# A change to a kernel

A Trainium2 kernel in raw Bass. Each change is traced through the code before it is run; then its result is given, and at the end why.

## The inputs

From the reference program:

~~~python
kernel_name = 'mk_lm_tower_d1_tok_ids1024_r4_3a3f6a'
~~~

The reference program's inputs, by name, type and shape:

~~~text
x: int32 [4, 512]
L0_tok_W: float32 [50257, 256]
L0_attn_Wq: float32 [256, 256]
L0_attn_bq: float32 [256]
L0_attn_Wk: float32 [256, 256]
L0_attn_bk: float32 [256]
L0_attn_Wv: float32 [256, 256]
L0_attn_bv: float32 [256]
L0_attn_Wo: float32 [256, 256]
L0_attn_bo: float32 [256]
L0_ffn_W_qkv: float32 [256, 768]
L0_ffn_b_qkv: float32 [768]
L0_ffn_W_gate: float32 [256, 8]
L0_ffn_b_gate: float32 [8]
L0_ffn_W_experts: float32 [8, 256, 256]
L0_ffn_b_experts: float32 [8, 256]
~~~

## The kernel

This version passes the check below. Parts that the changes do not touch are left out, as marked.

~~~python
from contextlib import ExitStack
import numpy as np
import concourse.bass as bass
from concourse import mybir
F32 = mybir.dt.float32
BF16 = mybir.dt.bfloat16
I32 = mybir.dt.int32
U32 = mybir.dt.uint32
ALU = mybir.AluOpType
ACT = mybir.ActivationFunctionType
AX = mybir.AxisListType
P = 128
B = 4
T = 512
NT = T // P
D = 256
NC = D // P
H = 16
HD = D // H
G = 4
GH = H // G
E = 8
TOP_K = 2
PARTS = 3
Q_PART = [0, 0, 1, 1, 0, 2]
K_PART = [0, 1, 0, 1, 2, 0]
NB = len(Q_PART)
SHIFT_ROW = NB * HD
# ... lines 29 to 35 stand in the diff
TWO_ONES = float(np.array([0x3F803F80], np.uint32).view(np.float32)[0])
# ... lines 37 to 52 stand in the diff
        def sb(name, shape, dt=F32):
            return ctx.enter_context(nc.sbuf_tensor(name, shape, dt))
        def sem(name):
            return ctx.enter_context(nc.semaphore(name))
# ... lines 57 to 60 left out
        h2 = sb("h2", [P, NT, D])
        y = h2
        xn = [sb(f"xn{k}", [P, NT, D]) for k in (0, 1)]
        xT = [sb(f"xT{k}", [P, NC, T]) for k in (0, 1)]
        w_q = sb("w_q", [P, NC, D])
        w_k = sb("w_k", [P, NC, D])
        w_v = sb("w_v", [P, NC, D])
        w_o = sb("w_o", [P, NC, D])
        w_qkv = sb("w_qkv", [P, NC, 3 * D])
        w_gate = sb("w_gate", [P, NC, E])
        w_exp = sb("w_exp", [P, NC, E, D])
        qk_bias = [sb(f"qk_bias{k}", [P, 2, NC]) for k in (0, 1)]
        v_bias = [sb(f"v_bias{k}", [P, D]) for k in (0, 1)]
        o_bias = sb("o_bias", [P, D])
        gate_bias = sb("gate_bias", [P, E])
        exp_bias = sb("exp_bias", [E, D])
        parts = [sb(f"parts{k}", [P, 4, PARTS, T], BF16) for k in (0, 1)]
        rest = [sb(f"rest{k}", [P, 2, T]) for k in (0, 1)]
        QS = [sb(f"QS{k}", [P, H, T], BF16) for k in (0, 1)]
        KS = [sb(f"KS{k}", [P, H, T], BF16) for k in (0, 1)]
        VS = [sb(f"VS{k}", [P, NT, H, VW]) for k in (0, 1)]
        prob = sb("prob", [P, 2, GH, T])
        OT = sb("OT", [P, T])
        AO = xn[FULL]
        AOT = xT[FULL]
# ... lines 86 to 90 left out
        ident = sb("ident", [P, P])
# ... lines 92 to 94 left out
        stats = sb("stats", [P, NT, 6])
# ... lines 96 to 109 left out
        combT = prob[0:E, 1, 0, :]
        before = sb("before", [P, E, E])
        rank = sb("rank", [P, NT, E])
        comb = sb("comb", [P, NT, E])
        SC = [ctx.enter_context(nc.psum_tensor(f"SC{i}", [P, T], F32)) for i in (0, 1)]
        ST = ctx.enter_context(nc.psum_tensor("ST", [P, 4, T], F32))
        OB = ctx.enter_context(nc.psum_tensor("OB", [P, T], F32))
# ... lines 117 to 122 stand in the diff
        s_gather = sem("other_rows_gathered")
        s_w = sem("qkv_weights_loaded")
        s_w2 = sem("other_weights_loaded")
        s_const = sem("constants_set")
        s_zero = sem("zeros_set")
        s_ones = sem("ones_set")
        s_stats = both("stats")
# ... lines 130 to 133 left out
        s_xn = both("xn")
        s_xT_ps = both("xT_in_psum")
        s_xT = both("xT")
        s_qk_ps = both("qk_in_psum")
        s_part1 = both("part1")
        s_rest = both("rest")
        s_part2 = both("part2")
        s_part3 = both("part3")
        s_v_ps = both("v_in_psum")
        s_v = both("v")
# ... lines 144 to 150 left out
        s_shT = both("shiftT")
# ... lines 152 to 158 left out
        s_norm = both("group_normalised")
        s_hb = sem("bo_added")
        s_ao_ps = sem("AO_turned")
        s_ao = sem("AOT")
        s_wo_ps = sem("projected")
        s_h2 = sem("h2")
        s_gate_ps = sem("gate_in_psum")
        s_gs = sem("gate_steps")
        s_gexp = sem("gate_exp")
        s_comb = sem("comb")
        s_comb_ps = sem("comb_turned")
        s_combT = sem("combT")
        s_eb_ps = sem("expert_bias_in_psum")
        s_y0 = sem("y_begun")
        s_moe_ps = sem("expert_in_psum")
        s_moe = sem("expert_added")
        s_yadd = sem("attention_added")
        s_out = sem("output_written")
        GATE_STEPS = 9
# ... lines 178 to 241 left out
        def _(pool):
# ... lines 243 to 265 left out
            pool.affine_select(out=before[:, :, :], in_=before[:, :, :], compare_op=ALU.is_gt, fill=0.0,
                               base=0, pattern=[[1, E], [-1, E]], channel_multiplier=0).then_inc(s_const, 1)
# ... lines 268 to 274 left out
            def third_part(kind, b, i):
                pool.wait_ge(s_part2[kind], at(b, 4, i + 1))
                pool.tensor_tensor(parts[kind][:, i, 2, :], rest[kind][:, i % 2, :], parts[kind][:, i, 1, :],
                                   ALU.subtract).then_inc(s_part3[kind], 1)
            def add_bo(b):
                pool.wait_ge(s_xn[LOCAL], at(b, NT, NT))
                for t in range(NT):
                    pool.tensor_tensor(h[:, b * NT + t, :], h[:, b * NT + t, :], o_bias[:, :], ALU.add)\
                        .then_inc(s_hb, 1)
# ... lines 284 to 292 stand in the diff
                    add_bo(b + 1)
                for g in range(G):
                    pool.wait_ge(s_norm[FULL], at(b, G, g + 1))
                    pool.wait_ge(s_moe, at(b, NT * E, NT * E))
                    part = y[:, :, g * GH * HD:(g + 1) * GH * HD]
                    pool.tensor_tensor(part, part, AF[:, :, :], ALU.add).then_inc(s_yadd, 1)
# ... lines 299 to 304 left out
            add_bo(0)
            with pool.Fori(0, B - 1) as b:
                row(b, True)
# ... lines 308 to 326 stand in the diff
                    act.wait_ge(s_shrow[kind], at(b, 32 * G, 32 * g))
                act.copy(shiftT[kind][:, :], X_bf[0:2 * GH, 0:T]).then_inc(s_shT[kind], 1)
            def copy_OT(kind, b, g):
                act.wait_ge(s_pv[kind], at(b, UNITS, NT * (g + 1)))
                if g > 0:
                    act.wait_ge(s_OT_ps[kind], at(b, G, g))
                elif kind == FULL:
                    act.wait_ge(s_OT_ps[LOCAL], at(b, G, G))
                act.copy(OT[:, :], OB[:, :]).then_inc(s_OT[kind], 1)
            def exps(kind, b, u):
# ... lines 337 to 341 left out
                for e in range(EXPS[kind]):
                    n = EXPS[kind] * u + e
                    act.wait_ge(s_st_ps[kind], at(b, EXPS[kind] * UNITS, n + 1))
                    if kind == FULL:
                        dst, src = prob[:, slot, 2 * e:2 * e + 2, :], ST[:, 2 * e:2 * e + 2, :]
                    else:
                        w = 2 * P if u % NT < NT - 1 else P
                        dst, src = prob[:, slot, :, 0:w], ST_local[:, 4 * slot:4 * slot + 4, 0:w]
                    act.activation(dst, src, ACT.Exp, scale=SCALE).then_inc(s_prob[kind], 1)
# ... lines 351 to 386 stand in the diff
                row(b, True)
# ... lines 388 to 397 stand in the diff
                dve.tensor_tensor(mean[kind][:, :], mean_e, mean_o, ALU.add).then_inc(s_join[kind], 1)
                dve.tensor_tensor(var[kind][:, :], sq_e, sq_o, ALU.add).then_inc(s_join[kind], 1)
                dve.wait_ge(s_join[kind], at(b, 4, 3))
                dve.scalar_tensor_tensor(out=apart[:, :], in0=apart[:, :], scalar=0.25, in1=apart[:, :],
                                         op0=ALU.mult, op1=ALU.mult).then_inc(s_join[kind], 1)
                dve.tensor_scalar(mean[kind][:, :], mean[kind][:, :], 0.5, None, ALU.mult).then_inc(s_mv[kind], 1)
                dve.wait_ge(s_join[kind], at(b, 4, 4))
                dve.scalar_tensor_tensor(out=var[kind][:, :], in0=var[kind][:, :], scalar=1.0 / D, in1=apart[:, :],
                                         op0=ALU.mult, op1=ALU.add).then_inc(s_mv[kind], 1)
            def norm_apply(kind, b):
                dve.wait_ge(s_rstd[kind], at(b, 1, 1))
                for t in range(NT):
# ... lines 410 to 432 stand in the diff
                dve.wait_ge(s_sc_ps[kind], at(b, n * H, k + 1))
                if kind == FULL:
                    dve.tensor_reduce(neg_max[FULL][:, i, head:head + 1], SC[k % 2][:, :], AX.X, ALU.max,
                                      negate=True).then_inc(s_max[kind], 1)
                else:
                    dve.tensor_reduce(neg_max[LOCAL][:, 2 * i:2 * i + 2, head],
                                      SC[k % 2][:, :].rearrange("p (w k) -> p w k", w=2), AX.X, ALU.max,
                                      negate=True).then_inc(s_max[kind], 1)
                if (k + 1) % (n * GH) == 0:
                    g = head // GH
                    own = neg_max[kind][:, :, g * GH:(g + 1) * GH]
                    dve.wait_ge(s_max[kind], at(b, n * H, k + 1))
                    if g > 0:
                        dve.wait_ge(s_shT_ps[kind], at(b, G, g))
                    dve.tensor_copy(shift[kind][:, :, 0:GH], own).then_inc(s_sh1[kind], 1)
                    dve.wait_ge(s_sh1[kind], at(b, G, g + 1))
                    dve.tensor_tensor(shift[kind][:, :, GH:2 * GH], own, shift[kind][:, :, 0:GH], ALU.subtract)\
                        .then_inc(s_sh[kind], 1)
            def normalise(kind, b, g):
                dve.wait_ge(s_OT_ps[kind], at(b, G, g + 1))
                o = X[:, :].rearrange("p (t i v) -> p t i v", t=NT, i=GH)
                dve.reciprocal(rden[:, :, :], o[:, :, :, HD]).then_inc(s_rden[kind], 1)
                dve.wait_ge(s_rden[kind], at(b, G, g + 1))
                if kind == FULL and g > 0:
                    dve.wait_ge(s_yadd, at(b, G, g))
                dst = AF[:, :, :] if kind == FULL else AO[:, :, g * GH * HD:(g + 1) * GH * HD]
                for t in range(NT):
                    last = dve.tensor_tensor(dst[:, t, :].rearrange("p (i d) -> p i d", i=GH), o[:, t, :, 0:HD],
                                             rden[:, t, :].unsqueeze(2).to_broadcast([P, GH, HD]), ALU.mult)
# ... lines 462 to 486 stand in the diff
                by_e = gexp[:, :, :].unsqueeze(3).to_broadcast([P, NT, E, E])
                by_j = gexp[:, :, :].unsqueeze(2).to_broadcast([P, NT, E, E])
                dve.tensor_tensor(above[:, :, :, :], by_j, by_e, ALU.is_gt)
                step(dve.tensor_tensor(equal[:, :, :, :], by_j, by_e, ALU.is_equal), 5)
                step(dve.tensor_tensor(equal[:, :, :, :], equal[:, :, :, :],
                                       before[:, :, :].unsqueeze(1).to_broadcast([P, NT, E, E]), ALU.mult), 6)
                step(dve.tensor_tensor(above[:, :, :, :], above[:, :, :, :], equal[:, :, :, :], ALU.add), 7)
                step(dve.tensor_reduce(rank[:, :, :], above[:, :, :, :], AX.X, ALU.add), 8)
                step(dve.scalar_tensor_tensor(out=rank[:, :, :], in0=rank[:, :, :], scalar=TOP_K - 0.5,
# ... lines 496 to 518 stand in the diff
                    leave_rest(LOCAL, b + 1, 0)
                    leave_rest(LOCAL, b + 1, 1)
                dve.wait_ge(s_hb, at(b, NT, NT))
                dve.wait_ge(s_out, at(b, 16, 1))
# ... lines 523 to 562 stand in the diff
            with dve.Fori(0, B - 1) as b:
                row(b, True)
            row(B - 1, False)
# ... lines 566 to 598 stand in the diff
                if k >= 2:
# ... lines 600 to 606 stand in the diff
                bank = SC[k % 2]
                if kind == FULL:
                    pe.matmul(bank[:, :], QS[FULL][0:SHIFT_ROW, head, i * P:(i + 1) * P], KS[FULL][0:SHIFT_ROW, head, :],
                              start=True, stop=True).then_inc(s_sc_ps[FULL], 1)
                    return
                for w in (2 * i, 2 * i + 1):
# ... lines 613 to 623 left out
                    mm = pe.matmul(bank[:, o + P:o + 2 * P], ident_bf[:, :], mask_q[:, :], start=False,
                                   stop=(w % 2 == 1), skip_group_check=True)
                mm.then_inc(s_sc_ps[LOCAL], 1)
            def turn_shift(kind, b, g):
                pe.wait_ge(s_sh[kind], at(b, G, g + 1))
                for t in range(NT):
                    mm = pe.transpose(X_bf[0:2 * GH, t * P:(t + 1) * P], shift[kind][:, t, :], ident_bf[:, :])
                mm.then_inc(s_shT_ps[kind], 1)
            def scores(kind, b, u, e):
# ... lines 633 to 636 left out
                if kind == FULL:
# ... lines 638 to 641 left out
                    for i in (2 * e, 2 * e + 1):
                        head = g * GH + i
                        mm = pe.matmul(ST[:, i, :], KS[FULL][0:KROWS, head, keys], QS[FULL][0:KROWS, head, :],
# ... lines 645 to 650 left out
                for i in range(GH):
                    head = g * GH + i
                    bank = ST_local[:, 4 * (u % 2) + i, :]
                    pe.matmul(bank[:, 0:w], KS[LOCAL][0:KROWS, head, keys], QS[LOCAL][0:KROWS, head, kt * P:kt * P + w],
                              start=(i % 2 == 0), stop=False, skip_group_check=True)
                    mm = pe.matmul(bank[:, 0:P], ident_bf[:, :], mask_k[:, :], start=False, stop=(i % 2 == 1),
                                   skip_group_check=True)
                mm.then_inc(s_st_ps[LOCAL], 1)
            def times_v(kind, b, u, half=0):
# ... lines 660 to 663 left out
                if kt == 0:
                    if g > 0:
                        pe.wait_ge(s_OT[kind], at(b, G, g))
                    elif kind == FULL:
                        pe.wait_ge(s_y0, at(b, 2, 1))
# ... lines 669 to 671 left out
                for i in range(GH):
                    mm = pe.matmul(OB[VW * i:VW * (i + 1), columns], VS[kind][:, kt, g * GH + i, :],
                                   prob[:, u % 2, i, source], start=(kt == 0 and half == 0),
                                   stop=(kt == NT - 1), skip_group_check=True)
                if kind == LOCAL or half == 1:
                    mm.then_inc(s_pv[kind], 1)
            def turn_O(kind, b, g):
                pe.wait_ge(s_OT[kind], at(b, G, g + 1))
                for t in range(NT):
                    mm = pe.transpose(X[:, t * P:(t + 1) * P], OT[:, t * P:(t + 1) * P], ident[:, :])
                mm.then_inc(s_OT_ps[kind], 1)
            def slots(kind, b, more):
# ... lines 684 to 707 stand in the diff
                        row_scores(*step)
                    if u > 0 and kind == FULL:
# ... lines 710 to 808 stand in the diff
_INS = ['x', 'L0_tok_W', 'L0_attn_Wq', 'L0_attn_bq', 'L0_attn_Wk', 'L0_attn_bk', 'L0_attn_Wv', 'L0_attn_bv',
        'L0_attn_Wo', 'L0_attn_bo', 'L0_ffn_W_qkv', 'L0_ffn_b_qkv', 'L0_ffn_W_gate', 'L0_ffn_b_gate',
        'L0_ffn_W_experts', 'L0_ffn_b_experts']
# ... lines 812 to 827 left out
~~~

## The check

Each version is built for the chip and then run in the instruction-level simulator with its race detector on. The run must end, and the outputs must be finite and agree with the reference within bounds. A version can fail by a data race, a semaphore race, a deadlock, NaN or inf, wrong values, a read of memory that it has not written, or a refusal by the build. The simulator fills memory that was never written with NaN and refuses most reads of bytes that still belong to an earlier tile.

## Change 1, to the kernel above

~~~diff
--- before.py
+++ after.py
@@ -29,7 +29,7 @@
 KROWS = SHIFT_ROW + 2
 VW = 32
 UNITS = G * NT
-LEAD = 7
+LEAD = (7, 6)
 EPS = 1e-5
 NEG = -1.0e38
 SCALE = float(HD) ** -0.5
@@ -37,16 +37,21 @@
 LOCAL, FULL = 0, 1
 SMAX_TILES = (2, 4)
 EXPS = (1, 2)
-BEHIND = [0] * NT + [2, 2, 3] * 4
+PAIRS = NT * E // 4
+BESIDE = [0, 0, 0, 0, 4, 6, 6, 6, 2]
+BIAS_PAIR = 2
+FIRST_SHIFT = 2
 def at(b, per_batch, k):
     return b * per_batch + k
-def qk_bank(kind, i):
-    return (i + 2) % 4 if kind == LOCAL else i
+def expert_bank(s):
+    return 2 * (s // E) + s % 2, s % E // 2, (s + 2) % 4
 def ahead_of(kind, b, u, more):
-    if u + LEAD < H:
-        return [(kind, b, SMAX_TILES[kind] * (u + LEAD) + i) for i in range(SMAX_TILES[kind])]
+    head = u + LEAD[kind]
+    if head < H:
+        return [(kind, b, SMAX_TILES[kind] * head + i) for i in range(SMAX_TILES[kind])]
     if kind == FULL and more:
-        return [(LOCAL, b + 1, SMAX_TILES[LOCAL] * (u + LEAD - H) + i) for i in range(SMAX_TILES[LOCAL])]
+        first, end = (-(-SMAX_TILES[LOCAL] * LEAD[LOCAL] * (head - H + j) // LEAD[FULL]) for j in (0, 1))
+        return [(LOCAL, b + 1, k) for k in range(first, end)]
     return []
 def tower(nc, x, tok_w, wq, bq, wk, bk, wv, bv, wo, bo, wqkv, bqkv, wg, bg, wexp, bexp, out):
     with ExitStack() as ctx:
@@ -117,6 +122,8 @@
         X = ctx.enter_context(nc.psum_tensor("X", [P, T], F32))
         X_bf = X[:, :].bitcast(BF16)
         ST_local = ST[:, :, :].rearrange("p a (i w) -> p (a i) w", i=2)
+        xT_bank = [[SC[0][:, :], SC[1][:, :]], [ST[:, 0, :], ST[:, 1, :]]]
+        qk_bank = [[SC[0][:, :], SC[1][:, :], ST[:, 2, :], ST[:, 3, :]], [ST[:, i, :] for i in (2, 3, 0, 1)]]
         scratch = [nc.dram_tensor(f"scratch{k}", [4, P, PARTS, T], BF16).ap() for k in (0, 1)]
         s_ids = sem("ids_loaded")
         s_first = sem("first_rows_gathered")
@@ -284,9 +291,12 @@
             def row(b, more):
                 if more:
                     inv_std(LOCAL, b + 1)
-                    for i in range(4):
+                    for i in (0, 1):
                         third_part(LOCAL, b + 1, i)
                 inv_std(FULL, b)
+                if more:
+                    for i in (2, 3):
+                        third_part(LOCAL, b + 1, i)
                 for i in range(4):
                     third_part(FULL, b, i)
                 if more:
@@ -308,19 +318,16 @@
             row(B - 1, False)
         @block.scalar
         def _(act):
-            def turn_x(kind, b):
-                for c in range(NC):
-                    act.wait_ge(s_xT_ps[kind], at(b, NC, c + 1))
-                    act.copy(xT[kind][:, c, :], (ST[:, c, :] if kind == LOCAL else SC[c][:, :]))\
-                        .then_inc(s_xT[kind], 1)
-            def two_parts(kind, b, m):
-                for i in (2 * m, 2 * m + 1):
-                    act.wait_ge(s_qk_ps[kind], at(b, 4, i + 1))
-                    act.activation(parts[kind][:, i, 0, :], ST[:, qk_bank(kind, i), :], ACT.Identity,
-                                   bias=qk_bias[kind][:, i % 2, m:m + 1]).then_inc(s_part1[kind], 1)
-                for i in (2 * m, 2 * m + 1):
-                    act.wait_ge(s_rest[kind], at(b, 4, i + 1))
-                    act.copy(parts[kind][:, i, 1, :], rest[kind][:, i % 2, :]).then_inc(s_part2[kind], 1)
+            def first_part(kind, b, i):
+                act.wait_ge(s_qk_ps[kind], at(b, 4, i + 1))
+                act.activation(parts[kind][:, i, 0, :], qk_bank[kind][i], ACT.Identity,
+                               bias=qk_bias[kind][:, i % 2, i // 2:i // 2 + 1]).then_inc(s_part1[kind], 1)
+            def second_part(kind, b, i):
+                act.wait_ge(s_rest[kind], at(b, 4, i + 1))
+                act.copy(parts[kind][:, i, 1, :], rest[kind][:, i % 2, :]).then_inc(s_part2[kind], 1)
+            def copy_AO(b, c):
+                act.wait_ge(s_ao_ps, at(b, NC, c + 1))
+                act.copy(AOT[:, c, :], ST[:, c, :]).then_inc(s_ao, 1)
             def copy_shift(kind, b, g):
                 act.wait_ge(s_shT_ps[kind], at(b, G, g + 1))
                 if g > 0:
@@ -351,36 +358,48 @@
             def slots(kind, b, more):
                 for u in range(UNITS):
                     exps(kind, b, u)
-                    if u % 4 == 1 and u < 12:
+                    if u % 4 == 1 + kind and u < 12:
                         copy_shift(kind, b, u // 4 + 1)
-                    if u == 13 and kind == FULL and more:
+                    if u == 14 and kind == FULL and more:
                         copy_shift(LOCAL, b + 1, 0)
                     if u % 4 == 0 and u > 0:
                         copy_OT(kind, b, u // 4 - 1)
                 copy_OT(kind, b, G - 1)
             def row(b, more):
                 slots(LOCAL, b, more)
-                if more:
-                    turn_x(LOCAL, b + 1)
-                    two_parts(LOCAL, b + 1, 0)
+                copy_AO(b, 0)
+                if more:
+                    first_part(LOCAL, b + 1, 0)
+                    first_part(LOCAL, b + 1, 1)
+                copy_AO(b, 1)
+                if more:
+                    second_part(LOCAL, b + 1, 0)
+                    second_part(LOCAL, b + 1, 1)
+                    first_part(LOCAL, b + 1, 2)
+                    first_part(LOCAL, b + 1, 3)
                 for c in range(NC):
-                    act.wait_ge(s_ao_ps, at(b, NC, c + 1))
-                    act.copy(AOT[:, c, :], SC[c][:, :]).then_inc(s_ao, 1)
-                if more:
-                    two_parts(LOCAL, b + 1, 1)
-                turn_x(FULL, b)
-                for m in range(NC):
-                    two_parts(FULL, b, m)
+                    act.wait_ge(s_xT_ps[FULL], at(b, NC, c + 1))
+                    act.copy(xT[FULL][:, c, :], xT_bank[FULL][c]).then_inc(s_xT[FULL], 1)
+                if more:
+                    second_part(LOCAL, b + 1, 2)
+                    second_part(LOCAL, b + 1, 3)
                 act.wait_ge(s_gs, at(b, GATE_STEPS, 3))
                 act.activation(gexp[:, :, :], logit[:, :, :], ACT.Exp).then_inc(s_gexp, 1)
+                for m in range(NC):
+                    first_part(FULL, b, 2 * m)
+                    first_part(FULL, b, 2 * m + 1)
+                    second_part(FULL, b, 2 * m)
+                    second_part(FULL, b, 2 * m + 1)
                 act.wait_ge(s_comb_ps, at(b, 1, 1))
                 act.copy(combT[:, :], X[0:E, :]).then_inc(s_combT, 1)
                 copy_shift(FULL, b, 0)
                 slots(FULL, b, more)
             act.wait_ge(s_w, 16 * QK_LOADS)
-            turn_x(LOCAL, 0)
             for m in range(NC):
-                two_parts(LOCAL, 0, m)
+                first_part(LOCAL, 0, 2 * m)
+                first_part(LOCAL, 0, 2 * m + 1)
+                second_part(LOCAL, 0, 2 * m)
+                second_part(LOCAL, 0, 2 * m + 1)
             copy_shift(LOCAL, 0, 0)
             act.wait_ge(s_w2, 16 * OTHER_LOADS)
             with act.Fori(0, B - 1) as b:
@@ -388,10 +407,10 @@
             row(B - 1, False)
         @block.vector
         def _(dve):
-            def norm_stats(kind, b):
-                for t in range(NT):
-                    src = h[:, b * NT + t, :] if kind == LOCAL else h2[:, t, :]
-                    dve.bn_stats(stats[:, t, :], src).then_inc(s_stats[kind], 1)
+            def row_stats(kind, b, t):
+                src = h[:, b * NT + t, :] if kind == LOCAL else h2[:, t, :]
+                dve.bn_stats(stats[:, t, :], src).then_inc(s_stats[kind], 1)
+            def mean_var(kind, b):
                 dve.wait_ge(s_stats[kind], at(b, NT, NT))
                 mean_e, sq_e, mean_o, sq_o = (stats[:, :, j] for j in (1, 2, 4, 5))
                 dve.tensor_tensor(apart[:, :], mean_e, mean_o, ALU.subtract).then_inc(s_join[kind], 1)
@@ -410,23 +429,24 @@
                     src = h[:, b * NT + t, :] if kind == LOCAL else h2[:, t, :]
                     dve.tensor_scalar(xn[kind][:, t, :], src, mean[kind][:, t:t + 1], rstd[kind][:, t:t + 1],
                                       ALU.subtract, ALU.mult).then_inc(s_xn[kind], 1)
-            def leave_rest(kind, b, m):
-                for i in (2 * m, 2 * m + 1):
-                    dve.wait_ge(s_part1[kind], at(b, 4, i + 1))
-                    if m > 0:
-                        dve.wait_ge(s_part3[kind], at(b, 4, i - 1))
-                    dve.scalar_tensor_tensor(out=rest[kind][:, i % 2, :], in0=ST[:, qk_bank(kind, i), :],
-                                             scalar=qk_bias[kind][:, i % 2, m:m + 1],
-                                             in1=parts[kind][:, i, 0, :], op0=ALU.add, op1=ALU.subtract)\
-                        .then_inc(s_rest[kind], 1)
-            def store_v(kind, b):
-                for j in range(2):
-                    dve.wait_ge(s_v_ps[kind], at(b, 2, j + 1))
-                    src = ST[:, 2 + j, :] if kind == LOCAL else SC[j][:, :]
-                    dve.tensor_tensor(VS[kind][:, 2 * j:2 * j + 2, :, 0:HD],
-                                      src.rearrange("p (t n d) -> p t n d", t=2, n=H),
-                                      v_bias[kind][:, :].rearrange("p (o n d) -> p o n d", o=1, n=H)
-                                      .to_broadcast([P, 2, H, HD]), ALU.add).then_inc(s_v[kind], 1)
+            def copy_x(b):
+                for c in range(NC):
+                    dve.wait_ge(s_xT_ps[LOCAL], at(b, NC, c + 1))
+                    dve.tensor_copy(xT[LOCAL][:, c, :], xT_bank[LOCAL][c]).then_inc(s_xT[LOCAL], 1)
+            def leave_rest(kind, b, i):
+                dve.wait_ge(s_part1[kind], at(b, 4, i + 1))
+                if i >= 2:
+                    dve.wait_ge(s_part3[kind], at(b, 4, i - 1))
+                dve.scalar_tensor_tensor(out=rest[kind][:, i % 2, :], in0=qk_bank[kind][i],
+                                         scalar=qk_bias[kind][:, i % 2, i // 2:i // 2 + 1],
+                                         in1=parts[kind][:, i, 0, :], op0=ALU.add, op1=ALU.subtract)\
+                    .then_inc(s_rest[kind], 1)
+            def store_v(kind, b, j):
+                dve.wait_ge(s_v_ps[kind], at(b, 2, j + 1))
+                dve.tensor_tensor(VS[kind][:, 2 * j:2 * j + 2, :, 0:HD],
+                                  SC[j][:, :].rearrange("p (t n d) -> p t n d", t=2, n=H),
+                                  v_bias[kind][:, :].rearrange("p (o n d) -> p o n d", o=1, n=H)
+                                  .to_broadcast([P, 2, H, HD]), ALU.add).then_inc(s_v[kind], 1)
             def maxima(kind, b, k):
                 n = SMAX_TILES[kind]
                 head, i = k // n, k % n
@@ -462,25 +482,35 @@
                 last.then_inc(s_norm[kind], 1)
             def slots(kind, b, more):
                 for u in range(UNITS):
-                    if u % 4 == 2 and u >= 6:
-                        normalise(kind, b, u // 4 - 1)
+                    if u % 4 == 2 - 2 * kind and u >= 6:
+                        normalise(kind, b, u // 4 - 1 - kind)
                     for step in ahead_of(kind, b, u, more):
                         maxima(*step)
                     if kind == LOCAL and more and u == 9:
-                        norm_stats(LOCAL, b + 1)
-                    if kind == LOCAL and more and u == 12:
+                        for t in range(NT):
+                            row_stats(LOCAL, b + 1, t)
+                        mean_var(LOCAL, b + 1)
+                    if kind == LOCAL and more and u == 11:
                         norm_apply(LOCAL, b + 1)
-                normalise(kind, b, G - 1)
-            def gate(b):
+                    if kind == LOCAL and more and u == 13:
+                        copy_x(b + 1)
+                for g in range(G - 1 - kind, G):
+                    normalise(kind, b, g)
+            def gate_step(b, ins, k):
+                ins.then_inc(s_gs, 1)
+                dve.wait_ge(s_gs, at(b, GATE_STEPS, k))
+            def gate_logits(b):
                 def step(ins, k):
-                    ins.then_inc(s_gs, 1)
-                    dve.wait_ge(s_gs, at(b, GATE_STEPS, k))
+                    gate_step(b, ins, k)
                 dve.wait_ge(s_gate_ps, at(b, 1, 1))
                 step(dve.tensor_tensor(logit[:, :, :], X[:, 0:NT * E].rearrange("p (t e) -> p t e", t=NT),
                                        gate_bias[:, :].unsqueeze(1).to_broadcast([P, NT, E]), ALU.add), 1)
                 step(dve.tensor_reduce(neg_top[:, :], logit[:, :, :], AX.X, ALU.max, negate=True), 2)
                 step(dve.tensor_tensor(logit[:, :, :], logit[:, :, :],
                                        neg_top[:, :].unsqueeze(2).to_broadcast([P, NT, E]), ALU.add), 3)
+            def gate_weights(b):
+                def step(ins, k):
+                    gate_step(b, ins, k)
                 dve.wait_ge(s_gexp, at(b, 1, 1))
                 step(dve.tensor_reduce(gden[:, :], gexp[:, :, :], AX.X, ALU.add), 4)
                 dve.reciprocal(grec[:, :], gden[:, :])
@@ -496,23 +526,28 @@
                                               in1=gexp[:, :, :], op0=ALU.is_lt, op1=ALU.mult), 9)
                 dve.tensor_tensor(comb[:, :, :], rank[:, :, :],
                                   grec[:, :].unsqueeze(2).to_broadcast([P, NT, E]), ALU.mult).then_inc(s_comb, 1)
-            def begin_y(b):
+            def add_biases(b, n):
+                dve.wait_ge(s_moe, at(b, NT * E, n))
                 for j in range(2):
                     dve.wait_ge(s_eb_ps, at(b, 2, j + 1))
                     src = (OB, X)[j][:, :].rearrange("p (t n) -> p t n", t=2)
-                    dve.tensor_tensor(y[:, 2 * j:2 * j + 2, :], src, h2[:, 2 * j:2 * j + 2, :], ALU.add)\
+                    dve.tensor_tensor(y[:, 2 * j:2 * j + 2, :], src, y[:, 2 * j:2 * j + 2, :], ALU.add)\
                         .then_inc(s_y0, 1)
-            def add_experts(b, s):
-                t, j = s // 4, s % 4
-                dve.wait_ge(s_moe_ps, at(b, NT * E // 2, s + 1))
-                for e in (2 * j, 2 * j + 1):
-                    if e == 0:
-                        dve.wait_ge(s_y0, at(b, 2, 2))
-                    else:
-                        dve.wait_ge(s_moe, at(b, NT * E, t * E + e))
-                    dve.scalar_tensor_tensor(out=y[:, t, :], in0=ST[:, j, (e % 2) * D:(e % 2 + 1) * D],
-                                             scalar=comb[:, t, e:e + 1], in1=y[:, t, :],
-                                             op0=ALU.mult, op1=ALU.add).then_inc(s_moe, 1)
+            def add_expert(b, n):
+                s = 2 * (n // 4) + n % 2
+                t, j, bank = expert_bank(s)
+                e = 2 * j + n % 4 // 2
+                if n % 4 < 2:
+                    dve.wait_ge(s_moe_ps, at(b, NT * E // 2, s + 1))
+                if n == 0:
+                    dve.wait_ge(s_comb, at(b, 1, 1))
+                elif n == 4 * BIAS_PAIR:
+                    dve.wait_ge(s_y0, at(b, 2, 2))
+                elif n % (2 * E) >= 2:
+                    dve.wait_ge(s_moe, at(b, NT * E, n - 1))
+                dve.scalar_tensor_tensor(out=y[:, t, :], in0=ST[:, bank, (e % 2) * D:(e % 2 + 1) * D],
+                                         scalar=comb[:, t, e:e + 1], in1=y[:, t, :],
+                                         op0=ALU.mult, op1=ALU.add).then_inc(s_moe, 1)
             def row(b, more):
                 slots(LOCAL, b, more)
                 if more:
@@ -523,40 +558,61 @@
                 for j in range(2):
                     dve.wait_ge(s_wo_ps, at(b, 2, j + 1))
                     dve.tensor_tensor(h2[:, 2 * j:2 * j + 2, :],
-                                      SC[j][:, :].rearrange("p (t n) -> p t n", t=2),
+                                      ST[:, j, :].rearrange("p (t n) -> p t n", t=2),
                                       h[:, bass.ds(b * NT + 2 * j, 2), :], ALU.add).then_inc(s_h2, 1)
-                dve.wait_ge(s_h2, at(b, 2, 2))
-                norm_stats(FULL, b)
+                    dve.wait_ge(s_h2, at(b, 2, j + 1))
+                    row_stats(FULL, b, 2 * j)
+                    row_stats(FULL, b, 2 * j + 1)
+                mean_var(FULL, b)
+                if more:
+                    store_v(LOCAL, b + 1, 0)
                 norm_apply(FULL, b)
                 if more:
-                    store_v(LOCAL, b + 1)
-                leave_rest(FULL, b, 0)
-                leave_rest(FULL, b, 1)
-                store_v(FULL, b)
-                gate(b)
-                begin_y(b)
+                    leave_rest(LOCAL, b + 1, 2)
+                    leave_rest(LOCAL, b + 1, 3)
+                    store_v(LOCAL, b + 1, 1)
+                gate_logits(b)
+                for i in range(4):
+                    leave_rest(FULL, b, i)
+                gate_weights(b)
+                for j in range(2):
+                    store_v(FULL, b, j)
                 k = 0
-                for n, behind in enumerate(BEHIND):
-                    add_experts(b, n)
-                    for _ in range(behind):
-                        maxima(FULL, b, k)
-                        k += 1
+                for q in range(PAIRS + 1):
+                    if q == BIAS_PAIR + 1:
+                        add_biases(b, 4 * (q - 1))
+                    adds = range(4 * (q - 1), 4 * q) if q > 0 else range(0)
+                    for i in range(max(len(adds), BESIDE[q])):
+                        if q == PAIRS and i < len(adds):
+                            add_expert(b, adds[i])
+                        if i < BESIDE[q] and q < PAIRS:
+                            maxima(FULL, b, k)
+                            k += 1
+                        if q < PAIRS and i < len(adds):
+                            add_expert(b, adds[i])
+                for i in range(BESIDE[PAIRS]):
+                    maxima(FULL, b, k)
+                    k += 1
                 slots(FULL, b, more)
             def set_ones(k):
                 dve.memset(KS[k][SHIFT_ROW:KROWS, :, :].bitcast(F32), TWO_ONES).then_inc(s_ones, 1)
                 dve.memset(VS[k][:, :, :, HD + 1:VW], 0.0).then_inc(s_ones, 1)
                 dve.memset(VS[k][:, :, :, HD:HD + 1], 1.0).then_inc(s_ones, 1)
             dve.memset(apart[:, :], 0.0).then_inc(s_out, 1)
+            set_ones(LOCAL)
             dve.wait_ge(s_first, 16 * NT)
-            norm_stats(LOCAL, 0)
+            for t in range(NT):
+                row_stats(LOCAL, 0, t)
+            mean_var(LOCAL, 0)
             norm_apply(LOCAL, 0)
-            set_ones(LOCAL)
+            copy_x(0)
             dve.wait_ge(s_w, 16 * QK_LOADS)
-            leave_rest(LOCAL, 0, 0)
-            leave_rest(LOCAL, 0, 1)
-            store_v(LOCAL, 0)
+            for i in range(4):
+                leave_rest(LOCAL, 0, i)
+            for j in range(2):
+                store_v(LOCAL, 0, j)
             set_ones(FULL)
-            for k in range(LEAD * SMAX_TILES[LOCAL]):
+            for k in range(LEAD[LOCAL] * SMAX_TILES[LOCAL]):
                 maxima(LOCAL, 0, k)
             dve.wait_ge(s_gather, 16 * NT * (B - 1))
             dve.wait_ge(s_w2, 16 * OTHER_LOADS)
@@ -566,33 +622,30 @@
         @block.tensor
         def _(pe):
             def turn_x(kind, b):
-                pe.wait_ge(s_xn[kind], at(b, NT, NT))
+                for t in range(NT):
+                    pe.wait_ge(s_xn[kind], at(b, NT, t + 1))
+                    for c in range(NC):
+                        mm = pe.transpose(xT_bank[kind][c][:, t * P:(t + 1) * P], xn[kind][:, t, c * P:(c + 1) * P],
+                                          ident[:, :])
+                        if t == NT - 1:
+                            mm.then_inc(s_xT_ps[kind], 1)
+            def project_qk(kind, b, i):
+                pe.wait_ge(s_xT[kind], at(b, NC, NC))
+                j, m = i % 2, i // 2
                 for c in range(NC):
-                    bank = ST[:, c, :] if kind == LOCAL else SC[c][:, :]
-                    for t in range(NT):
-                        mm = pe.transpose(bank[:, t * P:(t + 1) * P], xn[kind][:, t, c * P:(c + 1) * P], ident[:, :])
-                    mm.then_inc(s_xT_ps[kind], 1)
-            def project_qk(kind, b, m):
-                pe.wait_ge(s_xT[kind], at(b, NC, NC))
-                for j in range(2):
-                    i = 2 * m + j
+                    w = (w_q, w_k)[j][:, c, m * P:(m + 1) * P] if kind == LOCAL else \
+                        w_qkv[:, c, j * D + m * P:j * D + (m + 1) * P]
+                    mm = pe.matmul(qk_bank[kind][i], w, xT[kind][:, c, :], start=(c == 0), stop=(c == NC - 1))
+                mm.then_inc(s_qk_ps[kind], 1)
+            def project_v(kind, b, j):
+                if kind == LOCAL:
+                    pe.wait_ge(s_rest[LOCAL], at(b, 4, j + 1))
+                for t in (2 * j, 2 * j + 1):
                     for c in range(NC):
-                        w = (w_q, w_k)[j][:, c, m * P:(m + 1) * P] if kind == LOCAL else \
-                            w_qkv[:, c, j * D + m * P:j * D + (m + 1) * P]
-                        mm = pe.matmul(ST[:, qk_bank(kind, i), :], w, xT[kind][:, c, :],
+                        w = w_v[:, c, :] if kind == LOCAL else w_qkv[:, c, 2 * D:3 * D]
+                        mm = pe.matmul(SC[j][:, (t % 2) * D:(t % 2 + 1) * D], xT[kind][:, c, t * P:(t + 1) * P], w,
                                        start=(c == 0), stop=(c == NC - 1))
-                    mm.then_inc(s_qk_ps[kind], 1)
-            def project_v(kind, b):
-                for j in range(2):
-                    if kind == LOCAL:
-                        pe.wait_ge(s_rest[LOCAL], at(b, 4, j + 1))
-                    bank = ST[:, 2 + j, :] if kind == LOCAL else SC[j][:, :]
-                    for t in (2 * j, 2 * j + 1):
-                        for c in range(NC):
-                            w = w_v[:, c, :] if kind == LOCAL else w_qkv[:, c, 2 * D:3 * D]
-                            mm = pe.matmul(bank[:, (t % 2) * D:(t % 2 + 1) * D], xT[kind][:, c, t * P:(t + 1) * P], w,
-                                           start=(c == 0), stop=(c == NC - 1))
-                    mm.then_inc(s_v_ps[kind], 1)
+                mm.then_inc(s_v_ps[kind], 1)
             def row_scores(kind, b, k):
                 n = SMAX_TILES[kind]
                 head, i = k // n, k % n
@@ -600,7 +653,9 @@
                     pe.wait_ge(s_max[kind], at(b, n * H, k - 1))
                 elif kind == FULL:
                     pe.wait_ge(s_v[FULL], at(b, 2, 2))
-                elif not isinstance(b, int) or b > 0:
+                elif isinstance(b, int) and b == 0:
+                    pe.wait_ge(s_v[LOCAL], 2)
+                else:
                     pe.wait_ge(s_max[FULL], at(b - 1, 4 * H, 4 * H))
                 if head % 8 == 0 and i == 0:
                     pe.wait_ge(s_stacked[head // 8][kind], at(b, 16 * 2 * NB, 16 * 2 * NB))
@@ -684,24 +739,28 @@
                 for u in range(UNITS):
                     ahead = ahead_of(kind, b, u, more)
                     quarters = [ahead[i * len(ahead) // 4:(i + 1) * len(ahead) // 4] for i in range(4)]
-                    scores(kind, b, u, 0)
                     if kind == FULL:
+                        scores(kind, b, u, 0)
                         for step in quarters[0]:
                             row_scores(*step)
                         scores(kind, b, u, 1)
                         for step in quarters[1]:
                             row_scores(*step)
                     else:
+                        if u > 0:
+                            scores(kind, b, u, 0)
                         for step in quarters[0] + quarters[1]:
                             row_scores(*step)
-                    if u % 4 == 1 and u < 12:
+                    if u % 4 == 1 + kind and u < 12:
                         pe.wait_ge(s_shT[kind], at(b, G, u // 4 + 1))
-                        if u == 9:
+                        if u // 4 == 2:
                             pe.wait_ge(s_norm[kind], at(b, G, 1))
                         turn_shift(kind, b, u // 4 + 1)
-                    if u == 13 and kind == FULL and more:
+                    if u == 14 and kind == FULL and more:
                         pe.wait_ge(s_norm[FULL], at(b, G, 2))
                         turn_shift(LOCAL, b + 1, 0)
+                    if u == 15 and kind == FULL:
+                        turn_O_in(kind, b, u, more)
                     if u > 0:
                         times_v(kind, b, u - 1)
                     for step in quarters[2]:
@@ -710,99 +769,118 @@
                         times_v(kind, b, u - 1, 1)
                     for step in quarters[3]:
                         row_scores(*step)
-                    if u % 4 == 1 and u >= 5:
-                        if u < 12:
-                            pe.wait_ge(s_shT[kind], at(b, G, u // 4 + 2))
-                        else:
-                            pe.wait_ge(s_norm[kind], at(b, G, 2))
-                        if u == 13 and kind == FULL and more:
-                            pe.wait_ge(s_shT[LOCAL], at(b + 1, G, 1))
-                        turn_O(kind, b, u // 4 - 1)
+                    if u % 4 == 1 + 2 * kind and u >= 5 and u < 15:
+                        turn_O_in(kind, b, u, more)
+                    if kind == LOCAL and more and u == 12:
+                        turn_x(LOCAL, b + 1)
+                    if kind == LOCAL and more and u == 14:
+                        project_qk(LOCAL, b + 1, 0)
                 for half in range(1 + kind):
                     times_v(kind, b, UNITS - 1, half)
+            def turn_O_in(kind, b, u, more):
+                if u < 12:
+                    pe.wait_ge(s_shT[kind], at(b, G, u // 4 + 2))
+                elif kind == FULL and more:
+                    pe.wait_ge(s_shT[LOCAL], at(b + 1, G, 1))
+                else:
+                    pe.wait_ge(s_norm[kind], at(b, G, 2))
+                turn_O(kind, b, u // 4 - 1)
             def last_group(kind, b):
                 pe.wait_ge(s_norm[kind], at(b, G, G - 1))
                 turn_O(kind, b, G - 1)
-            def two_experts(b, s):
-                t, j = s // 4, s % 4
-                if t == 0:
-                    pe.wait_ge(s_rest[FULL], at(b, 4, j + 1))
-                else:
-                    pe.wait_ge(s_moe, at(b, NT * E, (t - 1) * E + 2 * j + 2))
-                for c in range(NC):
-                    mm = pe.matmul(ST[:, j, :], xT[FULL][:, c, t * P:(t + 1) * P], w_exp[:, c, 2 * j:2 * j + 2, :],
-                                   start=(c == 0), stop=(c == NC - 1))
-                mm.then_inc(s_moe_ps, 1)
+            def turn_AO(b, c):
+                pe.wait_ge(s_norm[LOCAL], at(b, G, 2 * (c + 1)))
+                for t in range(NT):
+                    mm = pe.transpose(ST[:, c, t * P:(t + 1) * P], AO[:, t, c * P:(c + 1) * P], ident[:, :])
+                mm.then_inc(s_ao_ps, 1)
+            def two_experts(b, s, c):
+                t, j, bank = expert_bank(s)
+                if c == 0 and s < 4:
+                    pe.wait_ge(s_rest[FULL], at(b, 4, s + 1))
+                elif c == 0:
+                    pe.wait_ge(s_moe, at(b, NT * E, 4 * (s // 2 - 2) + 3 + s % 2))
+                mm = pe.matmul(ST[:, bank, :], xT[FULL][:, c, t * P:(t + 1) * P], w_exp[:, c, 2 * j:2 * j + 2, :],
+                               start=(c == 0), stop=(c == NC - 1))
+                if c == NC - 1:
+                    mm.then_inc(s_moe_ps, 1)
             def row(b, more):
                 slots(LOCAL, b, more)
-                if more:
-                    turn_x(LOCAL, b + 1)
+                turn_AO(b, 0)
                 last_group(LOCAL, b)
                 if more:
-                    project_qk(LOCAL, b + 1, 0)
-                pe.wait_ge(s_norm[LOCAL], at(b, G, G))
-                for c in range(NC):
-                    for t in range(NT):
-                        mm = pe.transpose(SC[c][:, t * P:(t + 1) * P], AO[:, t, c * P:(c + 1) * P], ident[:, :])
-                    mm.then_inc(s_ao_ps, 1)
-                if more:
                     project_qk(LOCAL, b + 1, 1)
+                turn_AO(b, 1)
+                if more:
+                    project_qk(LOCAL, b + 1, 2)
                 pe.wait_ge(s_ao, at(b, NC, NC))
                 for j in range(2):
                     for t in (2 * j, 2 * j + 1):
                         for c in range(NC):
-                            mm = pe.matmul(SC[j][:, (t % 2) * D:(t % 2 + 1) * D], AOT[:, c, t * P:(t + 1) * P],
+                            mm = pe.matmul(ST[:, j, (t % 2) * D:(t % 2 + 1) * D], AOT[:, c, t * P:(t + 1) * P],
                                            w_o[:, c, :], start=(c == 0), stop=(c == NC - 1))
                     mm.then_inc(s_wo_ps, 1)
                 if more:
-                    project_v(LOCAL, b + 1)
+                    project_v(LOCAL, b + 1, 0)
+                    project_qk(LOCAL, b + 1, 3)
                 turn_x(FULL, b)
                 if more:
-                    pe.wait_ge(s_rest[LOCAL], at(b + 1, 4, 4))
-                    pe.wait_ge(s_v[LOCAL], at(b + 1, 2, 2))
-                for m in range(NC):
-                    project_qk(FULL, b, m)
-                project_v(FULL, b)
+                    project_v(LOCAL, b + 1, 1)
+                pe.wait_ge(s_xT[FULL], at(b, NC, NC))
                 for t in range(NT):
                     for c in range(NC):
                         mm = pe.matmul(X[:, t * E:(t + 1) * E], xT[FULL][:, c, t * P:(t + 1) * P], w_gate[:, c, :],
                                        start=(c == 0), stop=(c == NC - 1))
                 mm.then_inc(s_gate_ps, 1)
-                for n in range(4):
-                    two_experts(b, n)
-                pe.wait_ge(s_comb, at(b, 1, 1))
-                for t in range(NT):
-                    mm = pe.transpose(X[0:E, t * P:(t + 1) * P], comb[:, t, :], ident[:, :])
-                mm.then_inc(s_comb_ps, 1)
-                pe.wait_ge(s_combT, at(b, 1, 1))
+                if more:
+                    pe.wait_ge(s_rest[LOCAL], at(b + 1, 4, 4))
+                for i in range(4):
+                    project_qk(FULL, b, i)
+                if more:
+                    pe.wait_ge(s_v[LOCAL], at(b + 1, 2, 2))
                 for j in range(2):
-                    for t in (2 * j, 2 * j + 1):
-                        mm = pe.matmul((OB, X)[j][:, (t % 2) * D:(t % 2 + 1) * D], combT[:, t * P:(t + 1) * P],
-                                       exp_bias[:, :], start=True, stop=True)
-                    mm.then_inc(s_eb_ps, 1)
+                    project_v(FULL, b, j)
                 k = 0
-                for n in range(4, 4 * NT):
-                    two_experts(b, n)
-                    for _ in range(BEHIND[n]):
-                        row_scores(FULL, b, k)
-                        k += 1
-                pe.wait_ge(s_y0, at(b, 2, 2))
-                turn_shift(FULL, b, 0)
+                for q in range(PAIRS + 1):
+                    for i in range(4):
+                        if q < PAIRS:
+                            two_experts(b, 2 * q + i // 2, i % 2)
+                        for _ in range(BESIDE[q] * i // 4, BESIDE[q] * (i + 1) // 4):
+                            row_scores(FULL, b, k)
+                            k += 1
+                            if k == GH * SMAX_TILES[FULL] + FIRST_SHIFT:
+                                pe.wait_ge(s_y0, at(b, 2, 2))
+                                turn_shift(FULL, b, 0)
+                    if q == BIAS_PAIR - 1:
+                        pe.wait_ge(s_comb, at(b, 1, 1))
+                        for t in range(NT):
+                            mm = pe.transpose(X[0:E, t * P:(t + 1) * P], comb[:, t, :], ident[:, :])
+                        mm.then_inc(s_comb_ps, 1)
+                    if q == BIAS_PAIR:
+                        pe.wait_ge(s_combT, at(b, 1, 1))
+                        for j in range(2):
+                            for t in (2 * j, 2 * j + 1):
+                                mm = pe.matmul((OB, X)[j][:, (t % 2) * D:(t % 2 + 1) * D],
+                                               combT[:, t * P:(t + 1) * P], exp_bias[:, :], start=True, stop=True)
+                            mm.then_inc(s_eb_ps, 1)
                 slots(FULL, b, more)
+                if more:
+                    scores(LOCAL, b + 1, 0, 0)
                 last_group(FULL, b)
             pe.wait_ge(s_const, 5)
             pe.wait_ge(s_w, 16 * QK_LOADS)
             turn_x(LOCAL, 0)
-            project_qk(LOCAL, 0, 0)
-            project_qk(LOCAL, 0, 1)
-            project_v(LOCAL, 0)
-            for k in range(LEAD * SMAX_TILES[LOCAL]):
+            for i in range(4):
+                project_qk(LOCAL, 0, i)
+            for j in range(2):
+                project_v(LOCAL, 0, j)
+            for k in range(LEAD[LOCAL] * SMAX_TILES[LOCAL]):
                 row_scores(LOCAL, 0, k)
-            turn_shift(LOCAL, 0, 0)
+                if k + 1 == GH * SMAX_TILES[LOCAL] + FIRST_SHIFT:
+                    turn_shift(LOCAL, 0, 0)
             pe.wait_ge(s_rest[LOCAL], 4)
-            pe.wait_ge(s_v[LOCAL], 2)
             pe.wait_ge(s_ones, 6)
             pe.wait_ge(s_w2, 16 * OTHER_LOADS)
+            scores(LOCAL, 0, 0, 0)
             with pe.Fori(0, B - 1) as b:
                 row(b, True)
             row(B - 1, False)
~~~

### Trace

1. Hunks in order.
- Constants: `LEAD = (7, 6)`, `BESIDE` and `PAIRS = 8`, with `expert_bank` for the expert banks. `ahead_of` now spreads LOCAL tiles over FULL units.
- PSUM tables: `xT_bank` is LOCAL SC0/1, FULL ST0/1. `qk_bank` is LOCAL SC0, SC1, ST2, ST3 and FULL ST2, 3, 0, 1.
- Pool: `inv_std(FULL)` moves between LOCAL third parts 1 and 2.
- Scalar: first and second parts split, `copy_AO` from ST, LOCAL x copies gone, `copy_shift` moved to units 1 + kind and 14.
- Vector: `copy_x`, per-bank `store_v` from SC, `normalise` later for FULL, gate split in two, biases added in mid-stream, one expert per add.
- Tensor: `turn_x` at LOCAL unit 12, `project_qk(…, 0)` at 14, AO in ST, new expert order, `scores(LOCAL, b + 1, 0, 0)` before the last FULL group.

2. Counts. `sum(BESIDE)` is 4+6+6+6+2 = 24 = 6 heads × 4 tiles. FULL slots add heads 6..15 in u=0..9. For u=10..15 the LOCAL ranges are 0-2, 3-4, 5-6, 7-9, 10-11, 12-13: 14 tiles = 7 × 2. LOCAL slots then start at head 7. Both queues call the same function, so the counts agree.

3. Can LOCAL x overwrite live scores in SC? LOCAL tiles end at u=8. `turn_x` waits `s_xn`, raised by Vector after u=11. The last `maxima`, k=31, closes a head group and waits `s_max` for all 32 before that. Clear. `project_qk(…, 0)` into SC0 waits `s_xT`, raised by `copy_x` at u=13, which needs only PE's u=12. PE's u=13 wait is `s_norm` 2, from Vector u=10. No cycle.

4. End of LOCAL slots. `turn_AO(b, 0)` writes ST0 and waits `s_norm` 2, which covers groups 0 and 1, columns 0-127. Are the exponentials out of ST0? Lines 660-663 are left out, so the probability wait inside `times_v` is not visible. Independently, `last_group` waits `s_OT` 4, but only after `turn_AO(b, 0)`; the first transpose rests on that unseen wait, which any reader of `prob[:, u % 2, …]` needs for its own data. AO column block 1 waits `s_norm` 4.

5. Output projection: ST0/1 after `s_ao` both. Vector reads them, adds h, takes statistics. `turn_x(FULL)` reuses ST0/1 only after `s_xn[FULL]`, hence after the h2 reads. Writing `xn[FULL]` = AO follows `s_wo_ps`, so the AO transposes are over. xT[FULL] = AOT is written after `s_xT_ps`, after the projections on the in-order PE.

6. LOCAL b+1 parts meanwhile. Scalar: copy_AO 0, first 0/1 (SC0/1), copy_AO 1, second 0/1, first 2/3. Part 3 needs PE's `project_qk(…, 3)`, behind `project_v(…, 0)`, which waits `s_rest` 1; Vector gives that straight after its slots. Pool does thirds 0/1, then `inv_std(FULL)`, so Vector's `norm_apply(FULL)` proceeds. Vector's rests 2/3 wait `s_part3` 1 and 2, already available. Third 2 needs second 2, after Scalar's xT[FULL] copies, which need rstd already computed. No loop.

7. FULL projections: ST2/ST3 last held LOCAL parts 2/3; `pe.wait_ge(s_rest[LOCAL], at(b + 1, 4, 4))` frees them. ST0/1 are freed by the `s_xT[FULL]` wait. SC is freed by `s_v[LOCAL]` 2. Gate logits go to X, freed by `s_norm` 4 in `turn_AO(b, 1)`. Scalar takes the exponent after `s_gs` 3, and Vector reaches step 3 before FULL rests: no wait crosses.

8. Experts. s=0,1,2,3 use banks 2,3,0,1, matching FULL qk i=0..3, under `s_rest` s+1. s=4 waits 3: adds n=0,1,2 finish s=0's two experts at n=2. s=5 waits 4, finishing s=1 at n=3. s=8 waits 11, s=9 waits 12; s=15 waits 24. Each matches the second half of s-4. Vector q=1 takes 0..3 while PE is on q=1; each side needs only the previous pair.

9. y dependence. n=2 waits 1, n=3 waits 2, n=4 waits 3: the previous write of the same t is two adds back, covered. n=0 waits comb and reads h2. At q=3 `add_biases` waits `s_moe` 8 and updates all four t; n=8 waits `s_y0` 2. n=16/17 start t=2/3, already biased and already covered. Every t gets its bias once.

10. X and OB: comb transposed after `s_comb`, copied, biases after `s_combT`. `turn_shift(FULL, 0)` comes when k reaches 18, at q=7, after `s_y0` 2; its `s_sh` needs maxima 15, in Vector q=6. At q=8 Vector does adds 28..31, then maxima 22 and 23; row score 23 waits only `s_max` 22. Consistent.

11. Does the first FULL `scores` overwrite an expert bank? s=14/15 now sit in banks 0/1, read by n=28..31; s=12/13 in 2/3. `scores(FULL, 0, 0)` writes banks 0/1, and nothing printed waits for `s_moe` 32 there. The waits are in lines 633-641, left out. A full-count wait is safe; one tuned to the former order (banks 0/1 free at 28) would not be. This stays open and is the main risk.

12. FULL slots. X sequence: shift 1 at u=2, shift 2 at u=6 (after copy 2), O0 at 7 (copy 3), shift 3 at 10 (`s_norm` 1, Vector u=8), O1 at 11 (copy 4), LOCAL shift at 14 (`s_norm` 2, Vector u=12), O2 at 15 (LOCAL copy). LOCAL shift 0 comes from tile 7, at u=13. Scalar's `copy_OT` g=1,2,3 needs O 0,1,2 turned: PE 7, 11, 15 before Scalar 8, 12 and end. In the last row u=15 waits `s_norm` 2. All are met.

13. LOCAL slots: O0 at 5, O1 at 9, O2 at 13, normalised at 6, 10, 14 and the end. Shift 3 at 9 waits `s_norm` 1. At u=1 shift 1 overwrites O3 of FULL; its `s_sh` follows Vector's `normalise(FULL, 3)` in queue order.

14. Early `scores(LOCAL, b + 1, 0, 0)` writes ST0/1 after the last FULL `times_v`, u=0 skips it, and the prologue supplies row 0's. Once per row. The removed `s_v[LOCAL]` 2 wait now stands in `row_scores` for b = 0. Prologue shift is at k=9, after tile 7.

15. New `tensor_copy` reads PSUM fp32 to SBUF, legal on Vector. Expert adds have one PSUM tensor input; legal.

16. Weighing: no visible cycle, miscount or stale bank. The riskiest access is the first FULL score matmul into ST0 after experts 14/15, whose wait is unseen; if it fell short, the failure would be a data race. The riskiest visible reuse, ST banks by experts, is closed by `4 * (s // 2 - 2) + 3 + s % 2`. The forecast is a pass.

Verdict before the run: it passes the check (chance of passing: 70 in 100).

### Result

The version passed the check.

## Why change 1 passed

A near version failed with a data race:

~~~text
RaceCondition: Single-core race (core 0)
READ(comb) without proper synchronization with prior op WRITE(comb) which is DVE instruction #143, but this READ is only synchronized with DVE instructions through #142.
Prior Instruction I-1506 : DVE TensorTensor wait:S[gate_steps]>=R[DVE_tmp_1503] out=[dt.float32@comb_set:[[32, 128], [1, 32]]] in=[dt.float32@rank_set:[[32, 128], [1, 32]], dt.float32@grec_set:[[4, 128], [1, 4], [0, 8]]] op=AluOpType.mult  update:S[comb]++1
[cut]
~~~

From that version to this one:

~~~diff
--- before.py
+++ after.py
@@ -540,5 +540,7 @@
                 if n % 4 < 2:
                     dve.wait_ge(s_moe_ps, at(b, NT * E // 2, s + 1))
-                if n == 4 * BIAS_PAIR:
+                if n == 0:
+                    dve.wait_ge(s_comb, at(b, 1, 1))
+                elif n == 4 * BIAS_PAIR:
                     dve.wait_ge(s_y0, at(b, 2, 2))
                 elif n % (2 * E) >= 2:
~~~

The easiest place to break is the first expert add. `gate_weights` ends with the write of `comb`, which raises `s_comb`. `add_expert` then reads `comb[:, t, e:e + 1]` as its scalar on the same Vector queue.

Before the change, `add_experts` waited for `s_y0` 2 when `e == 0`. That count came only after the PE's `s_comb` wait, the transpose of `comb`, `combT` and the bias matmuls, so it covered the write indirectly. Now adds n=0..7 run before `add_biases`, and `s_y0` is first awaited at n=8. The waits on `s_moe_ps` concern the expert matmuls, which need no `comb`, and `s_gs` stops at step 9, before the `comb` write.

The line that closes the gap is `dve.wait_ge(s_comb, at(b, 1, 1))` at n=0; later adds follow it on the queue. The near version lacks only this branch. Its message names READ(comb) against WRITE(comb), DVE #143 (I-1506), with the read synchronized only through #142. The reading instruction is cut from the message; n=0 is the likely one.

The deciding rule is in the message and in the Trainium skill's VectorE page: issue order and the DRAIN do not make a same-engine read-after-write safe. The stale per-partition scalar operand measured there is for two consecutive operations, and one operation between them removed it; here the two additions of `store_v` stand between, so what the message shows is missing synchronization, not a measured stale read.

On a chip. No chip run of this version is shown, and a pass in the simulator leaves that open.

The trace in hindsight. The forecast was right. Step 9 decided it with "n=0 waits comb", though it did not say why queue order is too little or that `s_y0` had covered `comb` before. Steps 4 and 11 rested on left-out lines: the probability wait in `times_v`, and the wait before FULL scores reuse banks 0/1, last read by n=28..31. The pass settles both for the simulator only.

To carry over. When consumers on one engine are moved ahead of a step whose semaphore had indirectly covered their operand, check that the first moved reader waits for that operand's own completion, even if its writer sits before it on the same queue.
